# A change to a kernel

A Trainium2 kernel in Tile. Each change is traced through the code before it is run; then its result is given, and at the end why.

## The kernel

This version passes the check below. Lines that stand in the diff are not repeated here, as marked.

~~~python
from contextlib import ExitStack
# ... lines 2 to 14 stand in the diff
KD = D // P
E = 8
# ... lines 17 to 24 stand in the diff
    tc: tile.TileContext,
    x: bass.AP,
    adj: bass.AP,
    gnn_w: list,
    gnn_a: list,
    router: list,
    w1: list,
    b1: list,
    w2: list,
    b2: list,
    bg: bass.AP,
    gbias: bass.AP,
# ... lines 37 to 84 stand in the diff
                nc.tensor.transpose(
                    pt[:, k * P : (k + 1) * P], gw[l][:, k, o * P : (o + 1) * P], ident
                )
            nc.vector.tensor_copy(wt[:, o, :], pt)
        for k in range(KD):
            pa = ps_c.tile([P, 2], F32, tag="c", name=f"pa{l}_{k}")
            for o in range(KD):
                nc.tensor.matmul(
                    pa,
                    lhsT=wt[:, o, k * P : (k + 1) * P],
                    rhs=av[:, o, :],
# ... lines 96 to 206 stand in the diff
                    lhsT=xt[:, k, t * P : (t + 1) * P],
                    rhs=gw[l][:, k, :],
                    start=(k == 0),
                    stop=(k == KD - 1),
                )
            if t % 2 == 0:
# ... lines 213 to 253 stand in the diff
                nc.tensor.matmul(
                    po[:, j, :],
                    lhsT=pT[:, 2 * h + j, :],
                    rhs=wh[:, 2 * h + j, 0:D],
# ... lines 258 to 276 stand in the diff
                nc.tensor.matmul(
                    pl[:, t, :],
                    lhsT=tT[:, k, t * P : (t + 1) * P],
                    rhs=rw[l][:, k, :],
                    start=(k == 0),
                    stop=(k == KD - 1),
                )
# ... lines 284 to 409 stand in the diff
    from concourse.bass_utils import run_bass_kernel_spmd as _run
    a = {n: _np.ascontiguousarray(v) for n, v in inputs.items()}
    def laid(v):
        return _np.ascontiguousarray(v)
    def scores(v):
        return laid(v.reshape(2, KD, P).transpose(2, 1, 0))
    def hidden(v):
        return laid(v.reshape(E, -1, P).transpose(2, 0, 1))
    nc = _bacc.Bacc("TRN2", target_bir_lowering=False, num_devices=1)
    arrays = {}
    def given(name, v):
        arrays[f"in_{name}_dram"] = v
        return nc.dram_tensor(
            f"in_{name}_dram", v.shape, mybir.dt.from_np(v.dtype), kind="ExternalInput"
        ).ap()
    n, g, d = a["x"].shape
    args = [
        given("x", a["x"].reshape(n * g, d)),
        given("adj", a["adj"].reshape(n * g, g)),
        [given(f"gnn_w{l}", a[f"L{l}_gnn_W"]) for l in range(2)],
        [given(f"gnn_a{l}", scores(a[f"L{l}_gnn_a"])) for l in range(2)],
        [given("router0", laid(a["L0_ffn_router_w"].T)), given("router1", a["L1_ffn_Wg"])],
        [given("w1_0", a["L0_ffn_w1"]), given("w1_1", a["L1_ffn_W1"])],
        [given("b1_0", hidden(a["L0_ffn_b1"])), given("b1_1", hidden(a["L1_ffn_b1"]))],
        [given("w2_0", a["L0_ffn_w2"]), given("w2_1", a["L1_ffn_W2"])],
        [given("b2_0", a["L0_ffn_b2"]), given("b2_1", a["L1_ffn_b2"])],
        given("bg", a["L1_ffn_bg"]),
        given("bias", a["L1_ffn_bias"]),
    ]
    out = nc.dram_tensor("out_dram", (n * g, d), F32, kind="ExternalOutput").ap()
    with tile.TileContext(nc) as tc:
        adj_ffn_kernel(tc, *args, out)
    r = _run(nc, [arrays], core_ids=[0])
    return r.results[0]["out_dram"].reshape(n, g, d)
~~~

## The check

Each version is built for the chip and then run in the instruction-level simulator with its race detector on. The run must end, and the outputs must be finite and agree with the reference within bounds. A version can fail by a data race, a semaphore race, a deadlock, NaN or inf, wrong values, a read of memory that it has not written, or a refusal by the build. The simulator fills memory that was never written with NaN and refuses most reads of bytes that still belong to an earlier tile. Tile gives a tile its slot at its first write; tiles of one tag take their slots in the order in which the code first writes them, while other ready work may be reordered; a deadlock over slots is found when the kernel is built.

## Change 1, to the kernel above

~~~diff
--- before.py
+++ after.py
@@ -2,13 +2,14 @@
 import concourse.bass as bass
 import concourse.tile as tile
 from concourse import mybir
-from concourse.masks import make_identity
+from concourse.masks import make_identity, make_upper_triangular
 from concourse._compat import with_exitstack
 F32 = mybir.dt.float32
 I32 = mybir.dt.int32
 AF = mybir.ActivationFunctionType
 ALU = mybir.AluOpType
 AX = mybir.AxisListType
+SP = mybir.EngineType.SP
 P = 128
 NG = 64
 D = 256
@@ -17,8 +18,13 @@
 TT = 4
 TB = TT * P
 NEG_BIG = 9000000000000000.0
+POS_BIG = 1e38
 LN_EPS = 1e-5
 ALPHA = 0.2
+SL = 256
+ST = SL // P
+ROW = D + 2
+META = D
 @with_exitstack
 def adj_ffn_kernel(
     ctx: ExitStack,
@@ -37,48 +43,84 @@
     out: bass.AP,
 ):
     nc = tc.nc
-    NB = x.shape[0] // TB
+    N = x.shape[0]
+    NT = N // P
+    NB = N // TB
+    CAP = N + SL
+    NS = 2 * N // SL + E - 1
     HC = [w.shape[2] // P for w in w1]
+    O2 = [KD * h * P for h in HC]
+    OB2 = [o + h * D for o, h in zip(O2, HC)]
+    OB1 = [o + D for o in OB2]
+    WC = [o + h for o, h in zip(OB1, HC)]
     const = ctx.enter_context(tc.tile_pool(name="const", bufs=1))
-    xpool = ctx.enter_context(tc.tile_pool(name="xpool", bufs=4))
-    mpool = ctx.enter_context(tc.tile_pool(name="mpool", bufs=3))
     work = ctx.enter_context(tc.tile_pool(name="work", bufs=2))
     small = ctx.enter_context(tc.tile_pool(name="small", bufs=2))
-    hpool = ctx.enter_context(tc.tile_pool(name="hpool", bufs=2))
-    ps_c = ctx.enter_context(tc.tile_pool(name="ps_c", bufs=3, space=bass.MemoryType.PSUM))
-    ps_h = ctx.enter_context(tc.tile_pool(name="ps_h", bufs=3, space=bass.MemoryType.PSUM))
-    ps_y = ctx.enter_context(tc.tile_pool(name="ps_y", bufs=2, space=bass.MemoryType.PSUM))
+    slot = ctx.enter_context(tc.tile_pool(name="slot", bufs=2))
+    ps_c = ctx.enter_context(tc.tile_pool(name="ps_c", bufs=4, space=bass.MemoryType.PSUM))
+    ps_s = ctx.enter_context(tc.tile_pool(name="ps_s", bufs=1, space=bass.MemoryType.PSUM))
     x_t = x.rearrange("(b t p) d -> b p t d", t=TT, p=P)
     adj_t = adj.rearrange("(b t p) j -> b p t j", t=TT, p=P)
     out_t = out.rearrange("(b t p) d -> b p t d", t=TT, p=P)
-    def load_block(b):
-        xb = xpool.tile([P, TT, D], F32, tag="xb", name=f"xb_{b}")
-        nc.sync.dma_start(out=xb, in_=x_t[b])
-        ai = work.tile([P, TT, NG], I32, tag="adj", name=f"adj_{b}")
-        nc.sync.dma_start(out=ai, in_=adj_t[b])
-        return xb, ai
-    first = load_block(0)
+    def dram(name, shape):
+        return nc.dram_tensor(name, shape, F32, kind="Internal").ap()
+    lists = [dram(f"lists{l}", (E * CAP + E * SL, ROW)) for l in range(2)]
+    res = [dram(f"res{l}", (2 * N, D)) for l in range(2)]
+    xres = [dram(f"xres{l}", (N, D)) for l in range(2)]
+    wcat = [dram(f"wcat{l}", (E, P, WC[l])) for l in range(2)]
+    res_t = [r.rearrange("(b t p k) d -> b p t (k d)", t=TT, p=P, k=2) for r in res]
+    xres_t = [r.rearrange("(b t p) d -> b p t d", t=TT, p=P) for r in xres]
     ident = const.tile([P, P], F32, name="ident")
     make_identity(nc, ident)
-    eps = const.tile([P, 1], F32, name="eps")
-    nc.gpsimd.memset(eps, LN_EPS)
+    imod = const.tile([P, NG], F32, name="imod")
+    nc.gpsimd.tensor_tensor(imod, ident[:, 0:NG], ident[:, NG : 2 * NG], ALU.add)
+    same = const.tile([P, P], F32, name="same")
+    nc.gpsimd.memset(same, 0.0)
+    for g in range(2):
+        r = slice(g * NG, (g + 1) * NG)
+        nc.gpsimd.memset(same[r, r], 1.0)
+    before = const.tile([P, P], F32, name="before")
+    make_upper_triangular(nc, before, 1.0, diag=False)
+    ones = const.tile([P, P], F32, name="ones")
+    nc.gpsimd.memset(ones, 1.0)
+    nhalf = const.tile([P, TT], F32, name="nhalf")
+    nc.gpsimd.memset(nhalf, -0.5)
     order = const.tile([P, E], F32, name="order")
+    eidx = const.tile([P, E], F32, name="eidx")
+    start = const.tile([P, E], F32, name="start")
+    upto = const.tile([P, E, E], F32, name="upto")
+    nc.gpsimd.memset(upto, 0.0)
     for e in range(E):
         nc.gpsimd.memset(order[:, e : e + 1], float(E - e))
-    p_bd = [const.tile([P, TT, P], F32, name=f"p_bd{i}") for i in range(2)]
-    for t in p_bd:
+        nc.gpsimd.memset(eidx[:, e : e + 1], float(e))
+        nc.gpsimd.memset(start[:, e : e + 1], float(e * CAP))
+        nc.gpsimd.memset(upto[:, e, 0 : e + 1], 1.0)
+    def counted(name, shape, pattern, base, mult):
+        ti = const.tile(shape, I32, name=f"{name}_i")
+        nc.gpsimd.iota(ti, pattern=pattern, base=base, channel_multiplier=mult)
+        t = const.tile(shape, F32, name=name)
+        nc.vector.tensor_copy(t, ti)
+        return t
+    token2 = counted("token2", [P, NT], [[2 * P, NT]], 0, 2)
+    steps = counted("steps", [P, N // SL], [[SL, N // SL]], 0, 0)
+    snum = counted("snum", [P, NS], [[1, NS]], 0, 0)
+    pad = const.tile([P, ST, ROW], F32, name="pad")
+    nc.gpsimd.memset(pad, 0.0)
+    nc.gpsimd.memset(pad[:, :, META : META + 1], float(2 * N))
+    nc.gpsimd.memset(pad[:, :, META + 1 : META + 2], -1.0)
+    padrow = counted("padrow", [P, ST], [[P, ST]], 0, 1)
+    pT_bd = [const.tile([P, TT, P], F32, name=f"pT_bd{i}") for i in range(2)]
+    for t in pT_bd:
         nc.gpsimd.memset(t, 0.0)
     gw = []
-    ga2 = []
     for l in range(2):
-        gw.append(const.tile([P, KD, D + 1], F32, name=f"gw{l}"))
-        ga2.append(const.tile([P, KD, P], F32, name=f"ga2_{l}"))
+        gw.append(const.tile([P, KD, D + 2], F32, name=f"gw{l}"))
         av = const.tile([P, KD, 2], F32, name=f"av{l}")
         nc.sync.dma_start(
             out=gw[l][:, :, 0:D], in_=gnn_w[l].rearrange("(k p) f -> p k f", p=P)
         )
         nc.sync.dma_start(out=av, in_=gnn_a[l])
-        wt = work.tile([P, KD, D], F32, tag="wh", name=f"wt{l}", bufs=1)
+        wt = work.tile([P, KD, D], F32, tag="xt", name=f"wt{l}")
         for o in range(KD):
             pt = ps_c.tile([P, D], F32, tag="c", name=f"pwt{l}_{o}")
             for k in range(KD):
@@ -96,111 +138,85 @@
                     start=(o == 0),
                     stop=(o == KD - 1),
                 )
-            wa = const.tile([P, 2], F32, name=f"wa{l}_{k}")
-            nc.vector.tensor_copy(wa, pa)
-            nc.vector.tensor_copy(gw[l][:, k, D : D + 1], wa[:, 0:1])
-            nc.vector.tensor_copy(ga2[l][:, k, :], wa[:, 1:2].to_broadcast([P, P]))
-    rw, b1s, b2s, w1s, w2s = [], [], [], [], []
+            nc.vector.tensor_copy(gw[l][:, k, D : D + 2], pa)
+    rw = []
     for l in range(2):
         t = const.tile([P, KD, E], F32, name=f"rw{l}")
-        nc.gpsimd.dma_start(out=t, in_=router[l].rearrange("(k p) e -> p k e", p=P))
+        nc.sync.dma_start(out=t, in_=router[l].rearrange("(k p) e -> p k e", p=P))
         rw.append(t)
-        t = const.tile([E, D], F32, name=f"b2_{l}")
-        nc.gpsimd.dma_start(out=t, in_=b2[l])
-        b2s.append(t)
-        t = const.tile([P, E, HC[l]], F32, name=f"b1_{l}")
-        nc.gpsimd.dma_start(out=t, in_=b1[l])
-        b1s.append(t)
-        w1s.append([])
-        w2s.append([])
+    gb2 = const.tile([P, 2, E], F32, name="gb2")
+    nc.sync.dma_start(out=gb2[:, 0, :], in_=bg.partition_broadcast(P))
+    nc.sync.dma_start(out=gb2[:, 1, :], in_=gbias.partition_broadcast(P))
+    def gather_weights(l):
+        q = nc.scalar
         for e in range(E):
-            t = const.tile([P, KD, HC[l] * P], F32, name=f"w1_{l}_{e}")
-            nc.gpsimd.dma_start(out=t, in_=w1[l][e].rearrange("(k p) f -> p k f", p=P))
-            w1s[l].append(t)
-            t = const.tile([P, HC[l], D], F32, name=f"w2_{l}_{e}")
-            nc.gpsimd.dma_start(out=t, in_=w2[l][e].rearrange("(k p) f -> p k f", p=P))
-            w2s[l].append(t)
-    gate_bias = const.tile([P, 2, E], F32, name="gate_bias")
-    nc.gpsimd.dma_start(out=gate_bias[:, 0, :], in_=bg.partition_broadcast(P))
-    nc.gpsimd.dma_start(out=gate_bias[:, 1, :], in_=gbias.partition_broadcast(P))
-    def mask_of(b, ai):
-        m = mpool.tile([P, TT, NG], F32, tag="m", name=f"m_{b}")
-        nc.vector.tensor_scalar(m, ai, 0.0, None, ALU.is_gt)
-        neg = mpool.tile([P, TT, NG], F32, tag="neg", name=f"neg_{b}")
-        nc.vector.tensor_scalar(neg, m, 1.0, NEG_BIG, ALU.subtract, ALU.mult)
-        return m, neg
-    def layernorm(xb, tag, name):
+            q.dma_start(
+                out=wcat[l][e, :, 0 : O2[l]].rearrange("p (k f) -> p k f", k=KD),
+                in_=w1[l][e].rearrange("(k p) f -> p k f", p=P),
+            )
+            q.dma_start(
+                out=wcat[l][e, :, O2[l] : OB2[l]].rearrange("p (k f) -> p k f", k=HC[l]),
+                in_=w2[l][e].rearrange("(k p) f -> p k f", p=P),
+            )
+        tb = work.tile([P, E, D], F32, tag="b2", name=f"tb{l}", bufs=1)
+        q.dma_start(
+            out=tb,
+            in_=b2[l].rearrange("e d -> (e d)").partition_broadcast(P).rearrange(
+                "p (e d) -> p e d", e=E
+            ),
+        )
+        if l == 0:
+            nc.vector.tensor_scalar(tb, tb, -1.0, None, ALU.add)
+        q.dma_start(out=wcat[l][:, :, OB2[l] : OB1[l]].rearrange("e p d -> p e d"), in_=tb)
+        t1 = work.tile([P, E, HC[l]], F32, tag="b1", name=f"t1_{l}")
+        q.dma_start(out=t1, in_=b1[l])
+        with nc.allow_non_contiguous_dma(reason="a few words of bias"):
+            q.dma_start(out=wcat[l][:, :, OB1[l] : WC[l]].rearrange("e p f -> p e f"), in_=t1)
+    def mask_of(b):
+        ai = work.tile([P, TT, NG], I32, tag="adj", name=f"adj_{b}")
+        nc.sync.dma_start(out=ai, in_=adj_t[b])
+        m = work.tile([P, TT, NG], F32, tag="cap", name=f"cap_{b}")
+        nc.gpsimd.tensor_scalar(m, ai, 0.0, POS_BIG, ALU.is_gt, ALU.mult)
+        nc.gpsimd.tensor_scalar(m, m, NEG_BIG, None, ALU.subtract)
+        return m
+    def layernorm(xb, outs, name):
         st = small.tile([P, TT, 6], F32, tag="st", name=f"st_{name}")
         mv = small.tile([P, TT, 2], F32, tag="mv", name=f"mv_{name}")
         for t in range(TT):
             nc.vector.bn_stats(st[:, t, :], xb[:, t, :])
             nc.vector.bn_aggr(mv[:, t, :], st[:, t, :])
-        sd = small.tile([P, TT], F32, tag="sd", name=f"sd_{name}")
-        nc.scalar.activation(sd, mv[:, :, 1], AF.Sqrt, bias=eps)
+        ve = small.tile([P, TT], F32, tag="ve", name=f"ve_{name}")
+        nc.vector.tensor_scalar(ve, mv[:, :, 1], LN_EPS, None, ALU.add)
         rs = small.tile([P, TT], F32, tag="rs", name=f"rs_{name}")
-        nc.vector.reciprocal(rs, sd)
-        xn = work.tile([P, TT, D], F32, tag=tag, name=f"xn_{name}", bufs=1)
-        for t in range(TT):
-            nc.vector.tensor_scalar(
-                xn[:, t, :],
-                xb[:, t, :],
-                mv[:, t, 0:1],
-                rs[:, t : t + 1],
-                ALU.subtract,
-                ALU.mult,
-            )
-        return xn
-    def transposed(xn, tag, name, bufs=1):
-        xt = work.tile([P, KD, TB], F32, tag=tag, name=f"xt_{name}", bufs=bufs)
+        nc.gpsimd.tensor_tensor(rs, ve, nhalf, ALU.pow)
+        nb = small.tile([P, TT], F32, tag="nb", name=f"nb_{name}")
+        nc.vector.scalar_tensor_tensor(nb, mv[:, :, 0], -1.0, rs, ALU.mult, ALU.mult)
+        for t in range(TT):
+            nc.scalar.activation(
+                outs(t), xb[:, t, :], AF.Identity, bias=nb[:, t : t + 1], scale=rs[:, t : t + 1]
+            )
+    def transposed(src, tag, name):
+        xt = work.tile([P, KD, TB], F32, tag=tag, name=f"xt_{name}")
         for k in range(KD):
             pt = ps_c.tile([P, TB], F32, tag="c", name=f"pt_{name}_{k}")
             for t in range(TT):
                 nc.tensor.transpose(
-                    pt[:, t * P : (t + 1) * P], xn[:, t, k * P : (k + 1) * P], ident
+                    pt[:, t * P : (t + 1) * P], src[:, t, k * P : (k + 1) * P], ident
                 )
             if k % 2 == 0:
                 nc.vector.tensor_copy(xt[:, k, :], pt)
             else:
                 nc.scalar.copy(xt[:, k, :], pt)
         return xt
-    def largest(lg, name):
-        mx = small.tile([P, TT], F32, tag="mx", name=f"mx_{name}", bufs=4)
-        nc.vector.tensor_reduce(mx, lg, AX.X, ALU.max)
-        eq = small.tile([P, TT, E], F32, tag="eq", name=f"eq_{name}")
-        nc.vector.tensor_tensor(
-            eq, lg, mx.unsqueeze(2).to_broadcast([P, TT, E]), ALU.is_equal
-        )
-        nc.vector.tensor_tensor(
-            eq, eq, order.unsqueeze(1).to_broadcast([P, TT, E]), ALU.mult
-        )
-        mo = small.tile([P, TT], F32, tag="mo", name=f"mo_{name}")
-        nc.vector.tensor_reduce(mo, eq, AX.X, ALU.max)
-        oh = small.tile([P, TT, E], F32, tag="oh", name=f"oh_{name}", bufs=4)
-        nc.vector.tensor_tensor(
-            oh, eq, mo.unsqueeze(2).to_broadcast([P, TT, E]), ALU.is_equal
-        )
-        return mx, oh
-    def attend(l, b, xb, mask):
+    def attend(l, b, xb, xs):
         name = f"g{l}_{b}"
-        m, neg = mask
-        xn = layernorm(xb, "xn", name)
-        yield
+        m = mask_of(b)
+        xn = work.tile([P, TT, D], F32, tag="xn", name=f"xn_{name}")
+        layernorm(xs, lambda t: xn[:, t, :], name)
         xt = transposed(xn, "xt", name)
-        yield
-        ps2 = ps_c.tile([P, TT, P], F32, tag="c", name=f"ps2_{name}")
-        for k in range(KD):
-            nc.tensor.matmul(
-                ps2.rearrange("p t j -> p (t j)"),
-                lhsT=ga2[l][:, k, :],
-                rhs=xt[:, k, :],
-                start=(k == 0),
-                stop=(k == KD - 1),
-            )
-        s2 = work.tile([P, TT, P], F32, tag="s2", name=f"s2_{name}")
-        nc.scalar.copy(s2, ps2)
-        wh = work.tile([P, TT, D + 1], F32, tag="wh", name=f"wh_{name}", bufs=1)
-        for t in range(TT):
-            pw = ps_c.tile([P, D + 1], F32, tag="c", name=f"pw_{name}_{t}")
+        wh = work.tile([P, TT, D + 2], F32, tag="wh", name=f"wh_{name}")
+        for t in range(TT):
+            pw = ps_c.tile([P, D + 2], F32, tag="c", name=f"pw_{name}_{t}")
             for k in range(KD):
                 nc.tensor.matmul(
                     pw,
@@ -213,41 +229,46 @@
                 nc.vector.tensor_copy(wh[:, t, :], pw)
             else:
                 nc.scalar.copy(wh[:, t, :], pw)
-            if t % 2 == 1:
-                yield
+        sm2 = work.tile([P, TT, NG], F32, tag="sm2", name=f"sm2_{name}")
+        nc.gpsimd.tensor_tensor(
+            sm2,
+            imod.unsqueeze(1).to_broadcast([P, TT, NG]),
+            wh[:, :, D + 1 : D + 2].to_broadcast([P, TT, NG]),
+            ALU.mult,
+        )
+        pe = ps_c.tile([P, TT, NG], F32, tag="c", name=f"pe_{name}")
+        nc.tensor.matmul(pe, lhsT=same, rhs=sm2, start=True, stop=False)
+        nc.tensor.matmul(
+            pe,
+            lhsT=ident,
+            rhs=wh[:, :, D : D + 1].to_broadcast([P, TT, NG]),
+            start=False,
+            stop=True,
+        )
         ee = work.tile([P, TT, NG], F32, tag="ee", name=f"ee_{name}")
-        for g in range(2):
-            r = slice(g * NG, (g + 1) * NG)
-            nc.vector.tensor_tensor(
-                ee[r], s2[r, :, r], wh[r, :, D : D + 1].to_broadcast([NG, TT, NG]), ALU.add
-            )
         if l == 1:
+            nc.scalar.copy(ee, pe)
             nc.vector.scalar_tensor_tensor(ee, ee, ALPHA, ee, ALU.mult, ALU.max)
-        nc.vector.tensor_tensor(ee, ee, m, ALU.mult)
-        nc.vector.tensor_tensor(ee, ee, neg, ALU.add)
+            nc.vector.tensor_tensor(ee, ee, m, ALU.min)
+        else:
+            nc.vector.tensor_tensor(ee, pe, m, ALU.min)
         mx = small.tile([P, TT], F32, tag="emx", name=f"emx_{name}")
-        nc.vector.tensor_reduce(mx, ee, AX.X, ALU.max)
-        nc.vector.tensor_tensor(
-            ee, ee, mx.unsqueeze(2).to_broadcast([P, TT, NG]), ALU.subtract
-        )
-        nc.scalar.activation(ee, ee, AF.Exp)
+        nc.vector.tensor_reduce(mx, ee, AX.X, ALU.max, negate=True)
         sm = small.tile([P, TT], F32, tag="esm", name=f"esm_{name}")
-        nc.vector.tensor_reduce(sm, ee, AX.X, ALU.add)
-        nc.vector.reciprocal(sm, sm)
-        pb = p_bd[l]
-        for g in range(2):
-            r = slice(g * NG, (g + 1) * NG)
-            nc.vector.tensor_tensor(
-                pb[r, :, r], ee[r], sm[r].unsqueeze(2).to_broadcast([NG, TT, NG]), ALU.mult
-            )
-        yield
-        yield
-        pp = ps_c.tile([P, TT, P], F32, tag="c", name=f"pp_{name}")
-        for t in range(TT):
-            nc.tensor.transpose(pp[:, t, :], pb[:, t, :], ident)
-        pT = work.tile([P, TT, P], F32, tag="s2", name=f"pT_{name}")
-        nc.vector.tensor_copy(pT, pp)
-        yield
+        for t in range(TT):
+            nc.scalar.activation(
+                ee[:, t, :], ee[:, t, :], AF.Exp, bias=mx[:, t : t + 1],
+                accum_out=sm[:, t : t + 1],
+            )
+        rc = small.tile([P, TT], F32, tag="erc", name=f"erc_{name}")
+        nc.vector.reciprocal(rc, sm)
+        nc.vector.tensor_tensor(ee, ee, rc.unsqueeze(2).to_broadcast([P, TT, NG]), ALU.mult)
+        pp = ps_c.tile([NG, TT, P], F32, tag="c", name=f"pp_{name}")
+        for t in range(TT):
+            nc.tensor.transpose(pp[:, t, :], ee[:, t, :], ident)
+        pT = pT_bd[b % 2]
+        nc.vector.tensor_copy(pT[0:NG, :, 0:NG], pp[:, :, 0:NG])
+        nc.scalar.copy(pT[NG:P, :, NG:P], pp[:, :, NG:P])
         for h in range(TT // 2):
             po = ps_c.tile([P, 2, D], F32, tag="c", name=f"po_{name}_{h}")
             for j in range(2):
@@ -258,19 +279,41 @@
                     start=True,
                     stop=True,
                 )
-            xh = xb[:, 2 * h : 2 * h + 2, :]
+            r = slice(2 * h, 2 * h + 2)
             ex = work.tile([P, 2, D], F32, tag="ex", name=f"ex_{name}_{h}")
-            nc.vector.tensor_scalar(ex, po, 0.0, None, ALU.min)
-            nc.vector.scalar_tensor_tensor(xh, po, 0.0, xh, ALU.max, ALU.add)
-            nc.scalar.activation(ex, ex, AF.Exp)
-            nc.vector.scalar_tensor_tensor(xh, ex, -1.0, xh, ALU.add, ALU.add)
-        yield
-    def route(l, b, xb, got):
+            nc.scalar.activation(ex, po, AF.Exp)
+            nc.vector.scalar_tensor_tensor(xb[:, r, :], po, 0.0, xs[:, r, :], ALU.max, ALU.add)
+            nc.vector.scalar_tensor_tensor(
+                xb[:, r, :], ex, 1.0, xb[:, r, :], ALU.min, ALU.add
+            )
+    def largest(lg, name):
+        mx = small.tile([P, TT], F32, tag="mx", name=f"mx_{name}", bufs=4)
+        nc.vector.tensor_reduce(mx, lg, AX.X, ALU.max)
+        eq = small.tile([P, TT, E], F32, tag="eq", name=f"eq_{name}")
+        nc.vector.tensor_tensor(
+            eq, lg, mx.unsqueeze(2).to_broadcast([P, TT, E]), ALU.is_equal
+        )
+        nc.vector.tensor_tensor(
+            eq, eq, order.unsqueeze(1).to_broadcast([P, TT, E]), ALU.mult
+        )
+        mo = small.tile([P, TT], F32, tag="mo", name=f"mo_{name}", bufs=4)
+        nc.vector.tensor_reduce(mo, eq, AX.X, ALU.max)
+        oh = small.tile([P, TT, E], F32, tag="oh", name=f"oh_{name}", bufs=4)
+        nc.vector.tensor_tensor(
+            oh, eq, mo.unsqueeze(2).to_broadcast([P, TT, E]), ALU.is_equal
+        )
+        return mx, mo, oh
+    cs = [const.tile([P, NT, 2], F32, name=f"cs{l}") for l in range(2)]
+    base = [start, start]
+    scatters = {}
+    def unordered(group, ins, keep=()):
+        tc.declare_no_dep(ins.ins, group=group, reason="rows of different tokens")
+        tc.add_to_no_dep_group(group, ins.ins)
+    def route(l, b, xb):
         name = f"r{l}_{b}"
-        tn = layernorm(xb, "xn", name)
-        yield
-        tT = transposed(tn, f"tT{l}", name, bufs=2)
-        yield
+        tn = work.tile([P, TT, ROW], F32, tag="tn", name=f"tn_{name}")
+        layernorm(xb, lambda t: tn[:, t, 0:D], name)
+        tT = transposed(tn, "tT", name)
         pl = ps_c.tile([P, TT, E], F32, tag="c", name=f"pl_{name}")
         for t in range(TT):
             for k in range(KD):
@@ -284,126 +327,239 @@
         lg = small.tile([P, TT, E], F32, tag="lg", name=f"lg_{name}")
         if l == 0:
             nc.vector.tensor_copy(lg, pl)
+            nc.gpsimd.tensor_tensor(xb, xb, tn[:, :, 0:D], ALU.add)
         else:
-            nc.vector.tensor_tensor(
-                lg, pl, gate_bias[:, 0:1, :].to_broadcast([P, TT, E]), ALU.add
-            )
-            nc.vector.tensor_tensor(
-                lg, lg, gate_bias[:, 1:2, :].to_broadcast([P, TT, E]), ALU.add
-            )
-        m1, oh1 = largest(lg, f"{name}a")
+            nc.vector.tensor_tensor(lg, pl, gb2[:, 0:1, :].to_broadcast([P, TT, E]), ALU.add)
+            nc.vector.tensor_tensor(lg, lg, gb2[:, 1:2, :].to_broadcast([P, TT, E]), ALU.add)
+        nc.sync.dma_start(out=xres_t[l][b], in_=xb)
+        m1, o1, oh1 = largest(lg, f"{name}a")
         l2 = small.tile([P, TT, E], F32, tag="l2", name=f"l2_{name}")
         nc.vector.scalar_tensor_tensor(l2, oh1, -1e30, lg, ALU.mult, ALU.add)
-        m2, oh2 = largest(l2, f"{name}b")
+        m2, o2, oh2 = largest(l2, f"{name}b")
+        mm = small.tile([P, TT, E], F32, tag="mm", name=f"mm_{name}")
+        nc.vector.tensor_tensor(mm, oh1, oh2, ALU.add)
+        pn = ps_c.tile([P, 2, TT * E], F32, tag="c", name=f"pn_{name}")
+        mf = mm.rearrange("p t e -> p (t e)")
+        nc.tensor.matmul(pn[:, 0, :], lhsT=before, rhs=mf, start=True, stop=True)
+        nc.tensor.matmul(pn[:, 1, :], lhsT=ones, rhs=mf, start=True, stop=True)
+        at = small.tile([P, TT + 1, E], F32, tag="at", name=f"at_{name}")
+        nc.vector.tensor_copy(at[:, 0, :], base[l])
+        for t in range(TT):
+            nc.vector.tensor_tensor(
+                at[:, t + 1, :], at[:, t, :], pn[:, 1, t * E : (t + 1) * E], ALU.add
+            )
+        base[l] = at[:, TT, :]
+        ps = small.tile([P, TT, E], F32, tag="ps", name=f"ps_{name}")
+        nc.vector.tensor_tensor(
+            ps, pn[:, 0, :].rearrange("p (t e) -> p t e", e=E), at[:, 0:TT, :], ALU.add
+        )
+        pos = small.tile([P, 2, TT], F32, tag="pos", name=f"pos_{name}")
+        for k, oh in enumerate((oh1, oh2)):
+            nc.vector.tensor_tensor(oh, oh, ps, ALU.mult)
+            nc.vector.tensor_reduce(pos[:, k, :], oh, AX.X, ALU.add)
+        ix = small.tile([P, 2, TT], I32, tag="ix", name=f"ix_{name}")
+        nc.vector.tensor_copy(ix, pos)
+        r = slice(b * TT, (b + 1) * TT)
+        nc.vector.tensor_copy(tn[:, :, META : META + 1], token2[:, r].unsqueeze(2))
+        nc.vector.tensor_scalar(
+            tn[:, :, META + 1 : META + 2], o1.unsqueeze(2), -1.0, float(E), ALU.mult, ALU.add
+        )
+        for t in range(TT):
+            for k in range(2):
+                ins = nc.gpsimd.indirect_dma_start(
+                    out=lists[l],
+                    out_offset=bass.IndirectOffsetOnAxis(ap=ix[:, k, t : t + 1], axis=0),
+                    in_=tn[:, t, :],
+                    in_offset=None,
+                )
+                unordered(f"lists{l}", ins)
         q = small.tile([P, TT], F32, tag="q", name=f"q_{name}")
         nc.vector.tensor_tensor(q, m2, m1, ALU.subtract)
         nc.scalar.activation(q, q, AF.Exp)
         c1 = small.tile([P, TT], F32, tag="c1", name=f"c1_{name}")
         nc.vector.tensor_scalar(c1, q, 1.0, None, ALU.add)
         nc.vector.reciprocal(c1, c1)
-        nc.vector.tensor_tensor(q, q, c1, ALU.mult)
-        cb = small.tile([P, TT, E], F32, tag=f"cb{l}", name=f"cb_{name}")
-        nc.vector.tensor_tensor(
-            cb, oh1, c1.unsqueeze(2).to_broadcast([P, TT, E]), ALU.mult
-        )
-        nc.vector.tensor_tensor(
-            oh2, oh2, q.unsqueeze(2).to_broadcast([P, TT, E]), ALU.mult
-        )
-        nc.vector.tensor_tensor(cb, cb, oh2, ALU.add)
-        if l == 0:
-            nc.vector.tensor_tensor(xb, xb, tn, ALU.add)
-        yield
-        yield
-        pc = ps_c.tile([E, TT, P], F32, tag="c", name=f"pc_{name}")
-        for t in range(TT):
-            nc.tensor.transpose(pc[:, t, :], cb[:, t, :], ident)
-        cT = work.tile([E, TT, P], F32, tag="cT", name=f"cT_{name}")
-        nc.vector.tensor_copy(cT, pc)
-        yield
-        for h in range(TT // 2):
-            pb = ps_c.tile([P, 2, D], F32, tag="c", name=f"pb_{name}_{h}")
+        nc.vector.tensor_copy(cs[l][:, r, 0:1], c1.unsqueeze(2))
+        nc.vector.tensor_tensor(cs[l][:, r, 1:2], q.unsqueeze(2), c1.unsqueeze(2), ALU.mult)
+    def plan(l):
+        b = base[l]
+        for h in range(ST):
+            pr = small.tile([P, E], F32, tag="pr", name=f"pr{l}_{h}")
+            nc.vector.tensor_tensor(
+                pr, b, padrow[:, h : h + 1].to_broadcast([P, E]), ALU.add
+            )
+            pi = small.tile([P, E], I32, tag="pi", name=f"pi{l}_{h}")
+            nc.vector.tensor_copy(pi, pr)
+            for e in range(E):
+                ins = nc.gpsimd.indirect_dma_start(
+                    out=lists[l],
+                    out_offset=bass.IndirectOffsetOnAxis(ap=pi[:, e : e + 1], axis=0),
+                    in_=pad[:, h, :],
+                    in_offset=None,
+                )
+                unordered(f"lists{l}", ins)
+        n = small.tile([P, E], F32, tag="n", name=f"n{l}")
+        nc.vector.tensor_tensor(n, b, start, ALU.subtract)
+        K = N // SL
+        gt = work.tile([P, E, K], F32, tag="gt", name=f"gt{l}", bufs=1)
+        nc.vector.tensor_tensor(
+            gt,
+            n.unsqueeze(2).to_broadcast([P, E, K]),
+            steps.unsqueeze(1).to_broadcast([P, E, K]),
+            ALU.is_gt,
+        )
+        ns = small.tile([P, E], F32, tag="ns", name=f"ns{l}")
+        nc.vector.tensor_reduce(ns, gt, AX.X, ALU.add)
+        cu = small.tile([P, E, E], F32, tag="cu", name=f"cu{l}")
+        nc.vector.tensor_tensor(cu, upto, ns.unsqueeze(1).to_broadcast([P, E, E]), ALU.mult)
+        cum = small.tile([P, E], F32, tag="cum", name=f"cum{l}")
+        nc.vector.tensor_reduce(cum, cu, AX.X, ALU.add)
+        ge = work.tile([P, NS, E], F32, tag="ge", name=f"ge{l}", bufs=1)
+        nc.vector.tensor_tensor(
+            ge,
+            cum.unsqueeze(1).to_broadcast([P, NS, E]),
+            snum.unsqueeze(2).to_broadcast([P, NS, E]),
+            ALU.is_le,
+        )
+        es = const.tile([P, NS], F32, name=f"es{l}")
+        nc.vector.tensor_reduce(es, ge, AX.X, ALU.add)
+        nc.vector.tensor_tensor(ge, ge, ns.unsqueeze(1).to_broadcast([P, NS, E]), ALU.mult)
+        us = small.tile([P, NS], F32, tag="us", name=f"us{l}")
+        nc.vector.tensor_reduce(us, ge, AX.X, ALU.add)
+        nc.vector.tensor_tensor(us, snum, us, ALU.subtract)
+        un = small.tile([P, NS], F32, tag="un", name=f"un{l}")
+        nc.vector.scalar_tensor_tensor(un, es, float(CAP // SL), us, ALU.mult, ALU.add)
+        tab = const.tile([P, 2, NS], I32, name=f"tab{l}")
+        nc.vector.tensor_copy(tab[:, 0, :], un)
+        nc.vector.tensor_scalar(tab[:, 1, :], es, float(E - 1), None, ALU.min)
+        return es, tab
+    def run_slot(l, s, es, tab):
+        name = f"s{l}_{s}"
+        func = AF.Gelu if l == 0 else AF.Relu
+        u = nc.values_load(
+            tab[0:1, 0, s : s + 1], engines=[SP], min_val=0, max_val=(E * CAP + E * SL) // SL - 1,
+            skip_runtime_bounds_check_because="the plan's units are within the lists",
+        )
+        e = nc.values_load(
+            tab[0:1, 1, s : s + 1], engines=[SP], min_val=0, max_val=E - 1,
+            skip_runtime_bounds_check_because="the plan's experts are below E",
+        )
+        wc = slot.tile([P, WC[l]], F32, tag="wc", name=f"wc_{name}", bufs=3)
+        nc.sync.dma_start(
+            out=wc, in_=wcat[l][bass.ds(e, 1), :, :].rearrange("o p f -> (o p) f")
+        )
+        xg = slot.tile([P, ST, ROW], F32, tag="xg", name=f"xg_{name}", bufs=3)
+        nc.sync.dma_start(
+            out=xg, in_=lists[l][bass.ds(u * SL, SL), :].rearrange("(t p) d -> p t d", p=P)
+        )
+        to = slot.tile([P, ST], I32, tag="to", name=f"to_{name}", bufs=3)
+        nc.vector.scalar_tensor_tensor(
+            to,
+            xg[:, :, META + 1],
+            es[:, s : s + 1],
+            xg[:, :, META],
+            ALU.not_equal,
+            ALU.add,
+        )
+        px = ps_s.tile([P, KD, SL], F32, tag="px", name=f"px_{name}")
+        for k in range(KD):
+            for t in range(ST):
+                nc.tensor.transpose(
+                    px[:, k, t * P : (t + 1) * P], xg[:, t, k * P : (k + 1) * P], ident
+                )
+        xT = slot.tile([P, KD, SL], F32, tag="xT", name=f"xT_{name}")
+        nc.vector.tensor_copy(xT, px)
+        hT = slot.tile([P, HC[l], SL], F32, tag="hT", name=f"hT_{name}")
+        for f in range(0, HC[l], 2):
+            ph = ps_s.tile([P, 2, SL], F32, tag="ph", name=f"ph_{name}_{f}", bufs=2)
             for j in range(2):
-                nc.tensor.matmul(
-                    pb[:, j, :], lhsT=cT[:, 2 * h + j, :], rhs=b2s[l], start=True, stop=True
-                )
-            xh = xb[:, 2 * h : 2 * h + 2, :]
-            nc.vector.tensor_tensor(xh, pb, xh, ALU.add)
-        got.append((tT, cb))
-        yield
-    def experts(l, b, xb, got):
-        tT, cb = got
-        func = AF.Gelu if l == 0 else AF.Relu
-        def first_product(e, hT):
-            for f in range(HC[l]):
-                ph = ps_h.tile([P, TB], F32, tag="h", name=f"ph{l}_{b}_{e}_{f}")
                 for k in range(KD):
+                    o = k * HC[l] * P + (f + j) * P
                     nc.tensor.matmul(
-                        ph,
-                        lhsT=w1s[l][e][:, k, f * P : (f + 1) * P],
-                        rhs=tT[:, k, :],
+                        ph[:, j, :],
+                        lhsT=wc[:, o : o + P],
+                        rhs=xT[:, k, :],
                         start=(k == 0),
                         stop=(k == KD - 1),
                     )
-                nc.scalar.activation(hT[:, f, :], ph, func, bias=b1s[l][:, e, f : f + 1])
-                yield
-        def second_product(e, hT):
-            for t in range(TT):
-                py = ps_y.tile([P, D], F32, tag="y", name=f"py{l}_{b}_{e}_{t}")
-                for f in range(HC[l]):
-                    nc.tensor.matmul(
-                        py,
-                        lhsT=hT[:, f, t * P : (t + 1) * P],
-                        rhs=w2s[l][e][:, f, :],
-                        start=(f == 0),
-                        stop=(f == HC[l] - 1),
-                    )
+                nc.scalar.activation(
+                    hT[:, f + j, :], ph[:, j, :], func,
+                    bias=wc[:, OB1[l] + f + j : OB1[l] + f + j + 1],
+                )
+        py = ps_s.tile([P, ST, D], F32, tag="py", name=f"py_{name}")
+        for t in range(ST):
+            for f in range(HC[l]):
+                nc.tensor.matmul(
+                    py[:, t, :],
+                    lhsT=hT[:, f, t * P : (t + 1) * P],
+                    rhs=wc[:, O2[l] + f * D : O2[l] + (f + 1) * D],
+                    start=(f == 0),
+                    stop=(f == HC[l] - 1),
+                )
+        ys = slot.tile([P, ST, D], F32, tag="ys", name=f"ys_{name}", bufs=3)
+        nc.vector.tensor_tensor(
+            ys, py, wc[:, OB2[l] : OB1[l]].unsqueeze(1).to_broadcast([P, ST, D]), ALU.add
+        )
+        for t in range(ST):
+            ins = nc.gpsimd.indirect_dma_start(
+                out=res[l],
+                out_offset=bass.IndirectOffsetOnAxis(ap=to[:, t : t + 1], axis=0),
+                in_=ys[:, t, :],
+                in_offset=None,
+                bounds_check=2 * N - 1,
+                oob_is_err=False,
+            )
+            unordered(f"res{l}", ins)
+    def combined(l, b):
+        xb = work.tile([P, TT, D], F32, tag="xs", name=f"xc{l}_{b}")
+        nc.sync.dma_start(out=xb, in_=xres_t[l][b])
+        yb = work.tile([P, TT, 2 * D], F32, tag="yb", name=f"yb{l}_{b}")
+        nc.sync.dma_start(out=yb, in_=res_t[l][b])
+        for t in range(TT):
+            for k in range(2):
                 nc.vector.scalar_tensor_tensor(
-                    xb[:, t, :], py, cb[:, t, e : e + 1], xb[:, t, :], ALU.mult, ALU.add
-                )
-                yield
-        before = None
-        for e in range(E):
-            hT = hpool.tile([P, HC[l], TB], F32, tag=f"hT{l}", name=f"hT{l}_{b}_{e}")
-            yield from first_product(e, hT)
-            if before is not None:
-                yield from second_product(*before)
-            before = (e, hT)
-        yield from second_product(*before)
-        if l == 1:
-            nc.sync.dma_start(out=out_t[b], in_=xb)
-    def both(body, chain):
-        body, chain = iter(body), iter(chain)
-        going = True
-        while going:
-            going = False
-            for it in (body, body, chain):
-                for _ in it:
-                    going = True
-                    break
-    blocks = {}
-    def start_block(b):
-        xb, ai = first if b == 0 else load_block(b)
-        blocks[b] = {"xb": xb, "ai": ai, 0: [], 1: []}
-    def chain(l, b):
-        if b >= NB or b < 0:
-            return
-        s = blocks[b]
-        if l == 0:
-            s["mask"] = mask_of(b, s["ai"])
-        yield from attend(l, b, s["xb"], s["mask"])
-        yield from route(l, b, s["xb"], s[l])
-    def body(l, b):
-        if b >= NB or b < 0:
-            return
-        s = blocks[b]
-        yield from experts(l, b, s["xb"], s[l][0])
-    start_block(0)
-    both(body(0, -1), chain(0, 0))
-    for i in range(NB + 1):
-        if i + 1 < NB:
-            start_block(i + 1)
-        both(body(0, i), chain(0, i + 1))
-        both(body(1, i - 1), chain(1, i))
+                    xb[:, t, :],
+                    yb[:, t, k * D : (k + 1) * D],
+                    cs[l][:, b * TT + t, k : k + 1],
+                    xb[:, t, :],
+                    ALU.mult,
+                    ALU.add,
+                )
+        return xb
+    for e in range(E):
+        u = e * ST
+        nc.sync.dma_start(
+            out=lists[0][E * CAP + e * SL : E * CAP + (e + 1) * SL, :].rearrange(
+                "(t p) d -> p t d", p=P
+            ),
+            in_=pad,
+        )
+        nc.sync.dma_start(
+            out=lists[1][E * CAP + e * SL : E * CAP + (e + 1) * SL, :].rearrange(
+                "(t p) d -> p t d", p=P
+            ),
+            in_=pad,
+        )
+    gather_weights(0)
+    gather_weights(1)
+    for l in range(2):
+        for b in range(NB):
+            xb = work.tile([P, TT, D], F32, tag="xb", name=f"xb{l}_{b}")
+            if l == 0:
+                xl = work.tile([P, TT, D], F32, tag="xs", name=f"xl_{b}")
+                nc.sync.dma_start(out=xl, in_=x_t[b])
+                xs = work.tile([P, TT, D], F32, tag="xs1", name=f"xs_{b}")
+                nc.gpsimd.tensor_scalar(xs, xl, 1.0, None, ALU.subtract)
+            else:
+                xs = combined(0, b)
+            attend(l, b, xb, xs)
+            route(l, b, xb)
+        es, tab = plan(l)
+        for s in range(NS):
+            run_slot(l, s, es, tab)
+    for b in range(NB):
+        xb = combined(1, b)
+        nc.sync.dma_start(out=out_t[b], in_=xb)
 def kernel(**inputs):
     import numpy as _np
     import concourse.bacc as _bacc
~~~

### Trace

1. Hunks in order.
 - Header: new import `make_upper_triangular`, constants SP, POS_BIG, `SL = 256`, `ST = 2`, `ROW = 258`, META.
 - Pools: xpool, mpool, hpool, ps_h and ps_y go; slot and ps_s arrive. Four sets of Internal DRAM buffers appear: lists, res, xres, wcat.
 - Constants: imod, same, before, ones, nhalf, counters, pad, pT_bd; gw widens to D+2.
 - Resident weights become wcat, written by `gather_weights`.
 - Mask, layernorm and attend are rewritten.
 - route scatters token rows into expert lists; `plan` makes slot tables; `run_slot` loads by register; `combined` gathers results.
 - The driver becomes layer by layer.

2. PSUM space. ps_c has one tag, bufs=4, and its largest tile `[P, 2, D]` or `[NG, TT, P]` is 512 fp32, one bank: 4 banks. ps_s: px `[P, 2, 256]` one bank, ph bufs=2 two banks, py `[P, 2, 256]` one bank. The sum is 8, exactly the memory.

3. Accumulation groups. In `pn` two single matmuls with start and stop share a bank on different columns; the second start clears bits, not data, and nothing accumulates later. In pl, ph and py each column group finishes its k or f loop before the next starts. `pe` opens with `start=True, stop=False` over all 256 columns and adds the second matmul on the same columns. By the Trainium skill's PSUM rule no open group loses its bits.

4. Engines and memory. GpSimd operands such as ai, cap, xl, wh, ve, nhalf, xb and tn are all SBUF. VectorE ops with a PSUM input take only one: `ps` reads pn and at, `ys` reads py and wc, xb reads po and xs. The move to partitions 64..127, `nc.scalar.copy(pT[NG:P, :, NG:P], pp[:, :, NG:P])`, is 64 lanes from 0 to 64, with both starts on quadrant edges. Whether GpSimd takes `ALU.pow` the Trainium skill does not say.

5. Attention values. same^T times imod*s2 gives, for row i, the s2 of member j in i's group; the ident matmul adds s1 of i. The cap is 1e38 - 9e15 where connected, -9e15 elsewhere; min gives the logit or -9e15, and a fully masked row is uniform as before. `negate=True` makes mx the bias of Exp, with one accum_out column per t. pp[j, i] goes to block columns i of its own group, and the off-diagonal blocks of pT_bd hold the memset zero. These agree with the old formula.

6. The ELU shift. `xs = x - 1`, then max(po,0) + min(exp(po),1) + xs equals x + elu. Layernorm ignores the shift. For layer 1, does combined(0, b) also carry -1? `tb` gets -1.0 when l == 0, and c1 + q*c1 = 1, so the sum carries -1. Layer 1's biases are unshifted, so the output is right. Layer 0 still adds tn into xb before the write to xres.

7. Row positions. `before` used as lhsT gives row m the sum over p < m, provided the helper fills zeros elsewhere. `at[0] = base`, `at[t+1] = at[t] + count`, and the next block starts from `at[:, TT, :]`. Tag at has 2 slots and needs only the previous block's. For N tokens, expert e starts at e*CAP with at most N rows, then 256 pad rows to n + 255 < CAP. No list reaches the next one.

8. Plan. ns = ceil(n/256), since steps are 0, 256, ..., N-256. The sum of ceilings is at most 2N/256 + 8 - 8/256, so its integer part is 2N/256 + 7 = NS. First trip s=0: es is the number of experts with cum <= 0, so empty experts are skipped and un = es*CAP/SL. Middle: unit es*CAP/SL + s - start. Last: an unused slot has es = 8 and unit E*CAP/SL + s - total, with at most 7 such slots; the tail has 8 pad units. Its expert is clamped to 7.

9. Are all bytes read ever written? A used slot reads at most 255 rows past n, and plan writes 256. The tail is written by the driver's 16 DMAs from pad, in both lists. A token row is 258 words: 256 by layernorm, META from token2, META+1 as E - o1, the first expert. wcat columns 0..O2, O2..OB2, OB2..OB1 and OB1..WC are each written for all E. Each token appears in two lists, so `to = 2*token + (first != es)` fills both res rows. Pad rows give 2N+1, above `bounds_check=2 * N - 1`, and are dropped. No NaN read remains.

10. Weight offsets. w1 at `k*HC*P + (f+j)*P` and w2 at `O2 + f*D` match the gather's "p (k f)" layouts. The loop `range(0, HC[l], 2)` with j in 0, 1 needs an even HC; the hidden sizes are not printed.

11. Could the scatters race? Their rows are disjoint: positions are unique, pads follow the tokens, and res rows are unique per token and choice. The Trainium skill warns that indices must be unique within one DMA; valid ones are, and the repeated 2N+1 is out of bounds. `unordered` drops edges only within its group.

12. Does the reader of lists or res wait for every scatter rather than the last? Each scatter names the whole tensor as its output, and DMAs through one queue are not ordered in completion. The read in `run_slot` and the one in `combined` are outside the group, so Tile's dependencies must carry all members. How the tracker keeps several unordered writers is not printed. This stays a residual risk, not a finding.

13. Slots. wc, xg, to and ys have three copies, xT, hT and ph two, px and py one; each is consumed inside its own slot, with no later first write needed to free an earlier tile. xs, xb, tn and yb pairs are likewise released by their block's own readers. No slot cycle appears.

14. Registers. Each slot loads u and e on SP and uses them at once in two DMAs. If ready loads were moved far ahead of blocked DMAs, register use could grow; that depends on the builder and is not shown.

15. SBUF. Resident weights vanish. work sums to about 100 KiB; slot, at HC=4, about 52 KiB; const is small. The total is below 208 KiB.

16. Forecast: the values, coverage and banks close. The riskiest new access is `in_=res_t[l][b]` after unordered scatters. Its bytes are covered by step 9, and its order rests on the reader being outside the group. Remaining doubts are that group tracking, GpSimd pow and register pressure. A pass is expected.

Verdict before the run: it passes the check (chance of passing: 70 in 100).

### Result

The version passed the check. It also gave the right result on a Trainium2 chip.

## Why change 1 passed

A near version read memory that it had not written, or went out of bounds:

~~~text
RuntimeError: Attempt to read data for sbuf tensor tn_r0_0_369 (id: 64) accessed memory that's partially uninitialized
~~~

From that version to this one:

~~~diff
--- before.py
+++ after.py
@@ -24,5 +24,5 @@
 SL = 256
 ST = SL // P
-ROW = D + 4
+ROW = D + 2
 META = D
 @with_exitstack
@@ -49,5 +49,4 @@
     CAP = N + SL
     NS = 2 * N // SL + E - 1
-    DUMP = 2 * N
     HC = [w.shape[2] // P for w in w1]
     O2 = [KD * h * P for h in HC]
@@ -67,8 +66,8 @@
         return nc.dram_tensor(name, shape, F32, kind="Internal").ap()
     lists = [dram(f"lists{l}", (E * CAP + E * SL, ROW)) for l in range(2)]
-    res = [dram(f"res{l}", (2 * N + SL, D)) for l in range(2)]
+    res = [dram(f"res{l}", (2 * N, D)) for l in range(2)]
     xres = [dram(f"xres{l}", (N, D)) for l in range(2)]
     wcat = [dram(f"wcat{l}", (E, P, WC[l])) for l in range(2)]
-    res_t = [r[0 : 2 * N, :].rearrange("(b t p k) d -> b p t (k d)", t=TT, p=P, k=2) for r in res]
+    res_t = [r.rearrange("(b t p k) d -> b p t (k d)", t=TT, p=P, k=2) for r in res]
     xres_t = [r.rearrange("(b t p) d -> b p t d", t=TT, p=P) for r in xres]
     ident = const.tile([P, P], F32, name="ident")
@@ -108,6 +107,5 @@
     pad = const.tile([P, ST, ROW], F32, name="pad")
     nc.gpsimd.memset(pad, 0.0)
-    padm = counted("padm", [P, ST], [[P, ST]], DUMP - 1, 1)
-    nc.vector.tensor_copy(pad[:, :, META : META + 1], padm.unsqueeze(2))
+    nc.gpsimd.memset(pad[:, :, META : META + 1], float(2 * N))
     nc.gpsimd.memset(pad[:, :, META + 1 : META + 2], -1.0)
     padrow = counted("padrow", [P, ST], [[P, ST]], 0, 1)
@@ -509,4 +507,6 @@
                 in_=ys[:, t, :],
                 in_offset=None,
+                bounds_check=2 * N - 1,
+                oob_is_err=False,
             )
             unordered(f"res{l}", ins)
~~~

The easiest place to break was the token row. Each scatter in `route` sends `in_=tn[:, t, :]`, the full ROW columns, so every column of `tn` must be written first. With `ROW = D + 2` the row is 256 columns from layernorm's `outs(t)`, one from `tn[:, :, META : META + 1]` and one from `tn[:, :, META + 1 : META + 2]`: 258 of 258.

The near version had `ROW = D + 4`, so 260 columns. The lines that differ add no writer for the last two, and the message names `tn_r0_0_369` as partially uninitialized. The scatter is the likely reader, since the message gives no instruction. `pad` was safe there because `memset(pad, 0.0)` covers the whole tile. The rule comes from the check: a version can fail by a read of memory that it has not written, as the near version did.

The other differing lines change where pad rows go. Here their META is 2N, their target is 2N+1 after `ALU.not_equal` adds one, and `bounds_check=2 * N - 1` with `oob_is_err=False` drops them. The near version instead gave `res` SL spare rows. Its run stopped on `tn`, so it shows nothing about that scheme.

The trace in hindsight. The forecast was right. Step 9 decided it by counting "258 words" and their three writers. Step 9's "Pad rows give 2N+1" holds when the slot's expert is not -1, which is always so, since es is at least 0.

Step 13 is false in "xs, xb, tn and yb pairs are likewise released by their block's own readers" only if a later block read them; none does, so it stands. Step 15's "about 100 KiB" follows from the printed tile shapes, apart from small tiles that grow with N or HC; its HC=4 is not printed. Steps 12 and 14 rested on the builder, step 4 on unstated support for `ALU.pow`, step 10 on an even HC. The pass settles all of these for this program, and the chip run agrees.

To carry over. When a tile row is widened to carry metadata and whole rows are then scattered by DMA, count the columns written against the row width before the first scatter.
